# Expert FFN phase: chunk gathers issued ahead of scatters, per-parity scatter semaphores, weight remainders moved to the Vector engine

A Trainium2 kernel in raw Bass, reviewed for correctness before it was run.

## The reference

~~~python
import numpy as np
import jax
import jax.numpy as jnp
def _softmax(x, axis=-1):
    return jax.nn.softmax(x, axis=axis)
def _gelu(x):
    return jax.nn.gelu(x, approximate=True)
def _silu(x):
    return jax.nn.silu(x)
def _sigmoid(x):
    return jax.nn.sigmoid(x)
def _layernorm(x, axis=-1, eps=1e-05):
    m = jnp.mean(x, axis=axis, keepdims=True)
    v = jnp.var(x, axis=axis, keepdims=True)
    return (x - m) / jnp.sqrt(v + eps)
def _scatter_add(tgt, idx, src, axis=0):
    return tgt.at[idx].add(src)
def _segment_sum(src, seg, n):
    return jax.ops.segment_sum(src, seg, n)
kernel_name = 'mk_xattn_ffn_d1_seqx_r4_062af2'
def setup_inputs(seed: int=0):
    np.random.seed(seed)
    _w = jnp.asarray
    def _rec_inputs():
        import jax
        import jax.numpy as jnp
        _rk = jax.random.key(seed)
        x = -0.0002928 + 1 * jax.random.normal(jax.random.fold_in(_rk, 1), (2, 1024, 256), jnp.float32)
        _lenS = 1024 - jax.random.randint(jax.random.fold_in(_rk, 7), (2,), 0, max(1, 1024 // 4) + 1, jnp.int32)
        _lenS2 = 77 - jax.random.randint(jax.random.fold_in(_rk, 8), (2,), 0, max(1, 77 // 4) + 1, jnp.int32)
        _ctx_1024P = jax.random.normal(jax.random.fold_in(_rk, 11), (2, 16, 256), jnp.float32)
        _ctx_1024c = jax.random.dirichlet(jax.random.fold_in(_rk, 511), 0.3 * jnp.ones((16,), jnp.float32), (2, 77))
        _ctx_1024t = jnp.einsum('bsk,bkd->bsd', _ctx_1024c, _ctx_1024P)
        _ctx_1024t = _ctx_1024t * jax.lax.rsqrt(jnp.mean(jnp.square(_ctx_1024t)) + 1e-12) * 0.953939
        ctx_1024 = -1.39393e-06 + 0.999914 * (_ctx_1024t + 0.3 * jax.random.normal(jax.random.fold_in(_rk, 611), (2, 77, 256), jnp.float32))
        _validS = jnp.arange(1024)[None, :] < _lenS[:, None]
        _validS2 = jnp.arange(77)[None, :] < _lenS2[:, None]
        _causal = jnp.tril(jnp.ones((1024, 1024), dtype=bool))
        mask_1x1xSxS2_ik0 = jnp.where(jnp.broadcast_to(_validS2[0:1, None, None, :], (1, 1, 1024, 77)), 0, 1).astype(jnp.int32)
        return (x, ctx_1024, mask_1x1xSxS2_ik0)
    x, ctx_1024, mask_1x1xSxS2_ik0 = _rec_inputs()
    def _L0_xattn_setup():
        import jax, jax.numpy as jnp
        import numpy as np
        B, L, E, H = (2, 512, 256, 16)
        Dh = E // H
        key = jax.random.key(seed)
        ks = jax.random.split(key, 12)
        s = 0.02
        inp = {'x_q': jax.random.normal(ks[0], (B, L, E), jnp.float32), 'x_k': jax.random.normal(ks[1], (B, L, E), jnp.float32), 'x_v': jax.random.normal(ks[2], (B, L, E), jnp.float32), 'mask': jnp.tril(jnp.ones((L, L), jnp.int32))[None, None], 'Wq': jax.random.normal(ks[3], (E, E), jnp.float32) * s, 'bq': jnp.zeros((E,), jnp.float32), 'Wk': jax.random.normal(ks[4], (E, E), jnp.float32) * s, 'bk': jnp.zeros((E,), jnp.float32), 'Wv': jax.random.normal(ks[5], (E, E), jnp.float32) * s, 'bv': jnp.zeros((E,), jnp.float32), 'Wo': jax.random.normal(ks[6], (E, E), jnp.float32) * s, 'bo': jnp.zeros((E,), jnp.float32)}
        return inp
    _L0_xattn_all = _L0_xattn_setup()
    _L0_xattn_in = {k: v for k, v in _L0_xattn_all.items() if k in ('Wq', 'bq', 'Wk', 'bk', 'Wv', 'bv', 'Wo', 'bo')}
    del _L0_xattn_all
    def _L0_ffn_setup():
        import jax, jax.numpy as jnp
        import numpy as np
        B, S, D, H, E, K = (4, 512, 256, 1024, 8, 2)
        CAPACITY_FACTOR = 1.5
        C = int(CAPACITY_FACTOR * B * S * K / E)
        key = jax.random.key(seed)
        ks = jax.random.split(key, 6)
        x = jax.random.normal(ks[0], (B, S, D), dtype=jnp.float32)
        w_router = jax.random.normal(ks[1], (D, E), dtype=jnp.float32) * 0.02
        w1 = jax.random.normal(ks[2], (E, D, H), dtype=jnp.float32) * 0.02
        b1 = jnp.zeros((E, H), dtype=jnp.float32)
        w2 = jax.random.normal(ks[3], (E, H, D), dtype=jnp.float32) * 0.02
        b2 = jnp.zeros((E, D), dtype=jnp.float32)
        return {'x': x, 'w_router': w_router, 'w1': w1, 'b1': b1, 'w2': w2, 'b2': b2}
    _L0_ffn_all = _L0_ffn_setup()
    _L0_ffn_in = {k: v for k, v in _L0_ffn_all.items() if k in ('w_router', 'w1', 'b1', 'w2', 'b2')}
    del _L0_ffn_all
    return {'x': x, 'ctx_1024': ctx_1024, 'mask_1x1xSxS2_ik0': mask_1x1xSxS2_ik0, 'L0_xattn_Wq': _L0_xattn_in['Wq'], 'L0_xattn_bq': _L0_xattn_in['bq'], 'L0_xattn_Wk': _L0_xattn_in['Wk'], 'L0_xattn_bk': _L0_xattn_in['bk'], 'L0_xattn_Wv': _L0_xattn_in['Wv'], 'L0_xattn_bv': _L0_xattn_in['bv'], 'L0_xattn_Wo': _L0_xattn_in['Wo'], 'L0_xattn_bo': _L0_xattn_in['bo'], 'L0_ffn_w_router': _L0_ffn_in['w_router'], 'L0_ffn_w1': _L0_ffn_in['w1'], 'L0_ffn_b1': _L0_ffn_in['b1'], 'L0_ffn_w2': _L0_ffn_in['w2'], 'L0_ffn_b2': _L0_ffn_in['b2']}
def reference(x, ctx_1024, mask_1x1xSxS2_ik0, L0_xattn_Wq, L0_xattn_bq, L0_xattn_Wk, L0_xattn_bk, L0_xattn_Wv, L0_xattn_bv, L0_xattn_Wo, L0_xattn_bo, L0_ffn_w_router, L0_ffn_w1, L0_ffn_b1, L0_ffn_w2, L0_ffn_b2):
    import jax
    import jax.numpy as jnp
    def _L0_xattn_ref(x_q, x_k, x_v, mask, Wq, bq, Wk, bk, Wv, bv, Wo, bo):
        import jax, jax.numpy as jnp
        import numpy as np
        B, L, E, H = (2, 512, 256, 16)
        Dh = E // H
        N, Lq, _ = x_q.shape
        Lk = x_k.shape[1]
        q = (x_q @ Wq.T + bq).reshape(N, Lq, H, Dh).transpose(0, 2, 1, 3)
        k = (x_k @ Wk.T + bk).reshape(N, Lk, H, Dh).transpose(0, 2, 1, 3)
        v = (x_v @ Wv.T + bv).reshape(N, Lk, H, Dh).transpose(0, 2, 1, 3)
        scores = jnp.einsum('bhqd,bhkd->bhqk', q, k) / jnp.sqrt(jnp.float32(Dh))
        scores = jnp.where(mask == 0, jnp.float32(-1000000000.0), scores)
        attn = jax.nn.softmax(scores, axis=-1)
        out = jnp.einsum('bhqk,bhkd->bhqd', attn, v)
        out = out.transpose(0, 2, 1, 3).reshape(N, Lq, E)
        return out @ Wo.T + bo
    def _L0_ffn_ref(x, w_router, w1, b1, w2, b2):
        import jax, jax.numpy as jnp
        import numpy as np
        B, S, D, H, E, K = (4, 512, 256, 1024, 8, 2)
        CAPACITY_FACTOR = 1.5
        C = int(CAPACITY_FACTOR * B * S * K / E)
        Bs, Ss, Ds = x.shape
        N = Bs * Ss
        xf = x.reshape(N, Ds)
        logits = xf @ w_router
        probs = jax.nn.softmax(logits, axis=-1)
        gate, eidx = jax.lax.top_k(probs, K)
        gate = gate / jnp.sum(gate, axis=-1, keepdims=True)
        oh = jax.nn.one_hot(eidx, E, dtype=jnp.float32)
        ohf = oh.reshape(N * K, E)
        pos = jnp.cumsum(ohf, axis=0) - 1.0
        posk = jnp.sum(pos * ohf, axis=-1).reshape(N, K).astype(jnp.int32)
        keep = posk < C
        gate = gate * keep.astype(gate.dtype)
        e_flat = eidx.reshape(-1)
        p_flat = jnp.where(keep, posk, 0).reshape(-1)
        contrib = (xf[:, None, :] * keep[..., None].astype(xf.dtype)).reshape(N * K, Ds)
        expert_in = jnp.zeros((E, C, Ds), dtype=xf.dtype).at[e_flat, p_flat].add(contrib)
        h = jax.nn.relu(jnp.einsum('ecd,edh->ech', expert_in, w1) + b1[:, None, :])
        expert_out = jnp.einsum('ech,eho->eco', h, w2) + b2[:, None, :]
        tok = expert_out[e_flat, p_flat].reshape(N, K, -1)
        y = jnp.sum(tok * gate[..., None], axis=1)
        return y.reshape(Bs, Ss, -1)
    x = x + _L0_xattn_ref(_layernorm(x, axis=-1), ctx_1024, ctx_1024, mask_1x1xSxS2_ik0, L0_xattn_Wq, L0_xattn_bq, L0_xattn_Wk, L0_xattn_bk, L0_xattn_Wv, L0_xattn_bv, L0_xattn_Wo, L0_xattn_bo)
    x = x + _L0_ffn_ref(_layernorm(x, axis=-1), L0_ffn_w_router, L0_ffn_w1, L0_ffn_b1, L0_ffn_w2, L0_ffn_b2)
    return x
_drawn_inputs = setup_inputs
def setup_inputs(seed=0):
    import zlib
    import numpy as np
    out = dict(_drawn_inputs(seed))
    spreads = {'L0_xattn_bq': (0.0, 0.8),
     'L0_xattn_bk': (0.0, 0.8),
     'L0_xattn_bv': (0.0, 0.1),
     'L0_xattn_bo': (0.0, 0.1),
     'L0_ffn_b1': (0.0, 0.1),
     'L0_ffn_b2': (0.0, 0.1)}
    factors = {'L0_xattn_Wq': 8.0, 'L0_xattn_Wk': 7.331}
    for name, (base, spread) in spreads.items():
        noise = np.random.default_rng([zlib.crc32(name.encode()), seed]).standard_normal(out[name].shape)
        drawn = base * np.exp(spread * noise) if base else spread * noise
        out[name] = jnp.asarray(drawn.astype(out[name].dtype))
    for name, factor in factors.items():
        out[name] = (out[name] * factor).astype(out[name].dtype)
    return out
~~~

## The kernel before

This version passed the check below.

Parts that the change does not touch are left out, as marked.

~~~python
from contextlib import ExitStack
import concourse.bass as bass
from concourse import mybir
ALU = mybir.AluOpType
ACT = mybir.ActivationFunctionType
AX = mybir.AxisListType
F32 = mybir.dt.float32
F32R = mybir.dt.float32r
F16 = mybir.dt.float16
BF16 = mybir.dt.bfloat16
I32 = mybir.dt.int32
U32 = mybir.dt.uint32
P = 128
NEG = -1.0e30
EPS = 1e-5
class Count:
    def __init__(self, reg, scale=1, offset=0):
        self.reg, self.scale, self.offset = reg, scale, offset
    def __add__(self, n):
        return Count(self.reg, self.scale, self.offset + n)
    def __sub__(self, n):
        return self + -n
# ... lines 23 to 25 left out
def at(n):
# ... lines 27 to 29 left out
    return v + n.offset if n.offset else v
def later(n, first):
    return not isinstance(n, int) or n > first
def at_most(n, top):
    return max(0, min(n, top)) if isinstance(n, int) else n
def xattn_moe_kernel(nc, x, ctx_in, mask, Wq, bq, Wk, bk, Wv, bv, Wo, bo, w_router, w1, b1, w2, b2, out):
    NB, SQ, D = x.shape
    NK = ctx_in.shape[1]
    NE, _, HID = w1.shape
    NH = 16
    DH = D // NH
    KT = D // P
    MT = HID // P
    NTOK = NB * SQ
    NT = NTOK // P
    TPB = SQ // P
    G = 2
    GT = G * P
    NM = NT // G
    MPB = TPB // G
    HK = P // DH
    HU = 4
    UPT = NH // HU
    UPM = G * UPT
    CAP = int(1.5 * NTOK * 2 / NE)
    CH = 256
    CPE = CAP // CH
    NCH = NE * CPE
    SLOTS = NE * CAP
    VW = 3 * DH + 1
    UC = HU * NK
    KC = HK * NK
# ... lines 62 to 65 left out
    TOK, GATE, XW = D, D + 1, D + 2
    xe = nc.dram_tensor("expert_in", (SLOTS, XW), F32, kind="Internal").ap()
    xe_v = xe.rearrange("(c t p) d -> p c t d", t=G, p=P)
    with ExitStack() as es:
        def sb(name, shape, dt=F32):
            return es.enter_context(nc.sbuf_tensor(name, shape, dt))
        def sem(name):
            return es.enter_context(nc.semaphore(name))
# ... lines 74 to 95 left out
        rows_v = rows.rearrange("p t (k d) -> p t k d", k=2)
        wh = sb("wh", [P, 2, 2 * KT * HID], F32R)
        def early(i, flat=False):
            v = wh[:, 1, i * KT * D:(i + 1) * KT * D]
            return v if flat else v.rearrange("p (k d) -> p k d", k=KT)
        wqh, wql, woh, wol, qh, ql = (early(i) for i in range(6))
# ... lines 102 to 159 left out
        gd = sb("gd", [P, G])
        ge = sb("ge", [P, G])
        g1 = sb("g1", [P, G])
        gt = sb("gt", [P, G, 2])
        ctok = sb("ctok", [P, 2, G], I32)
        cgate = sb("cgate", [P, 2, G])
        wraw = sb("wraw", [P, 2 * KT * HID])
        wl = sb("wl", [P, 2, 2 * KT * HID], F32R)
        hh = sb("hh", [P, 2, MT * CH], F32R)
        hl = sb("hl", [P, 2, MT * CH], F32R)
        kbh = hh[:].rearrange("p a b -> p (a b)")[:, 0:NB * KT * KC].rearrange("p (b r c) -> p b r c", b=NB, r=KT)
        kbl = hl[:].rearrange("p a b -> p (a b)")[:, 0:NB * KT * KC].rearrange("p (b r c) -> p b r c", b=NB, r=KT)
        ps = es.enter_context(nc.psum_tensor("ps", [P, 8, 512], F32))
        SC, PT, PV, TR, QB, WB = 0, 2, 4, 5, 6, 7
        def bank(i, k):
            return ps[:, i, :].rearrange("p (a b) -> p a b", a=k)
        S = {n: sem(n) for n in (
            "const_ready", "const_step", "x_loaded", "w_loaded", "w2_loaded", "small_loaded", "b2_loaded", "bias_loaded", "kb_head", "kb_rest", "v_split", "mask_loaded",
            "pe_setup", "act_setup", "dve_setup", "mask_ready",
            "xT_ready", "q_ready", "sc_ready", "pt_ready", "pv_ready", "oT_ready", "wo_ready", "x2T_ready",
            "lg_ready", "pos_ready",
            "stat_step", "rstd_ready", "rstd2_ready", "xn_ready", "xT_split", "xT_rest", "q_split", "q_rest",
            "max_ready", "exp_ready",
            "pth_ready", "ptl_ready", "o_done", "oT_split", "oT_rest",
            "xbo_ready", "x1_ready", "stat2_step", "xn2_ready", "x2T_copied",
            "lg_copied", "top_ready", "tix_ready", "route_step", "oh_ready", "run_ready", "slot_ready", "pick_ready",
            "sk_ready", "scattered", "zero_done", "rows_ready", "osum_part", "vpart_step",
            "wraw_loaded0", "wraw_loaded1", "w_head", "w_rest", "xc_loaded0", "xc_loaded1", "fxT_ready", "fxT_head", "fxT_rest",
            "h_ready", "h_relu", "h_head", "h_rest", "y_ready", "y_copied",
            "gd_ready", "ge_ready", "gate_step", "gates_ready", "x1_stored", "acc_clear", "tags_ready", "acc_gathered",
            "fin_ready", "y_scattered",
        )}
        block = es.enter_context(nc.Block())
        def vpart(i):
            return vcat[:, :, :, i * DH:(i + 1) * DH]
        def vview(t_):
            return t_.rearrange("p (b h d) -> p b h d", b=NB, h=NH)
        def macro_loop(eng, body):
            body(0)
            body(1)
            with eng.Fori(2, NM - 2) as m:
                body(Count(m))
            body(NM - 2)
            body(NM - 1)
            body(NM)
            body(NM + 1)
        def wait_apart(eng):
            eng.nop(nofuse=True)
        def batch_of(m):
            return at(m) // MPB
        def parts(m):
            if not isinstance(m, int):
                return True, True, True, True, True
            return m < NM, m + 1 < NM, m + 2 < NM, 1 <= m <= NM, 2 <= m <= NM + 1
        def ending(m):
            return isinstance(m, int) and m >= NM
        @block.sync
        def _(sp):
            half = NT // 2
            sp.dma_start(wnat[:, 0], Wq.rearrange("(r p) d -> p r d", p=P)).then_inc(S["w_loaded"], 16)
            sp.dma_start(wnat[:, 1], Wk.rearrange("(r p) d -> p r d", p=P)).then_inc(S["w_loaded"], 16)
# ... lines 221 to 228 left out
            for i in range(SLOTS // P // 8):
                sp.dma_start(xz[:, i * 8 * XW:(i + 1) * 8 * XW].rearrange("p (r d) -> p r d", d=XW),
                             zrow[:].unsqueeze(1).to_broadcast([P, 8, XW])).then_inc(S["zero_done"], 16)
            def load_weights(e, half):
                if later(e, 0):
                    sp.wait_ge(S["w_head"], at(2 * e + half - 1))
                    sp.wait_ge(S["w_rest"], at(2 * e + half - 1))
                if half == 0:
                    sp.dma_start(wraw[:, 0:KT * HID].rearrange("p (k h) -> p k h", k=KT),
                                 w1[at(e)].rearrange("(k p) h -> p k h", p=P)).then_inc(S["wraw_loaded0"], 16)
                else:
                    sp.dma_start(wraw[:, KT * HID:].rearrange("p (k d) -> p k d", k=MT),
                                 w2[at(e)].rearrange("(k p) d -> p k d", p=P)).then_inc(S["wraw_loaded1"], 16)
            def load_chunk(c, par):
                if later(c, 1):
                    sp.wait_ge(S["fxT_ready"], at(c - 1))
                    sp.wait_ge(S["tags_ready"], at(c - 1))
# ... lines 246 to 251 left out
            for i in range(NM // 2):
                ts = slice(i * 2 * G, (i + 1) * 2 * G)
                sp.wait_ge(S["x1_ready"], 2 * (i + 1))
                sp.dma_start(out_v[:, ts], xs[:, ts]).then_inc(S["x1_stored"], 16)
            sp.wait_ge(S["scattered"], at(16 * 2 * NT))
            load_chunk(0, 0)
            load_chunk(1, 1)
            def pair(ep, last):
                for a in range(2):
                    e = ep * 2 + a
                    for j in range(CPE):
                        i = a * CPE + j
                        c = ep * (2 * CPE) + i
                        if not (last and i >= 2 * CPE - 2):
                            load_chunk(c + 2, i % 2)
                        if not last and j >= 1:
                            load_weights(e + 2, j - 1)
            pair(0, False)
            with sp.Fori(1, NE // 2 - 1) as ep:
                pair(Count(ep), False)
            pair(NE // 2 - 1, True)
        @block.gpsimd
        def _(pool):
            g = nc.gpsimd
            g.memset(zrow[:, 0:TOK], 0.0)
            g.memset(zrow[:, TOK:TOK + 1], float(NTOK))
            g.memset(zrow[:, GATE:GATE + 1], 0.0).then_inc(S["const_ready"], 1)
            g.memset(identf[:], 0.0)
# ... lines 280 to 310 left out
            def norm1(m):
                if later(m, 0):
                    pool.wait_ge(S["xT_ready"], at(m))
                inverse_std(mv, rstd, "stat_step", "rstd_ready", m)
                pool.wait_ge(S["rstd_ready"], at(2 * (m + 1)))
                wait_apart(pool)
                g.tensor_tensor(xn[:], xs[:, bass.ds(at(m * G), G), :], mv[:, :, 0:1].to_broadcast([P, G, D]),
                                ALU.subtract).then_inc(S["xn_ready"], 1)
                pool.wait_ge(S["xn_ready"], at(2 * m + 1))
                wait_apart(pool)
# ... lines 321 to 333 left out
            for b in range(NB):
                ins = g.tensor_tensor(vview(vrest[:, 0, :])[:, b], vview(vf)[:, b], vpart(0)[:, b], ALU.subtract)
            ins.then_inc(S["vpart_step"], 1)
            pool.wait_ge(S["vpart_step"], 3)
            for b in range(NB):
                ins = g.tensor_tensor(vview(vrest[:, 1, :])[:, b], vview(vrest[:, 0, :])[:, b], vpart(1)[:, b], ALU.subtract)
            ins.then_inc(S["vpart_step"], 1)
            blocks(1)
            pool.wait_ge(S["zero_done"], at(16 * (SLOTS // P // 8)))
            def body(m):
# ... lines 344 to 367 left out
                if units:
                    if later(m, 0):
                        pool.wait_ge(S["x1_ready"], at(m))
                        wait_apart(pool)
# ... lines 372 to 375 left out
                if slots:
                    pool.wait_ge(S["sk_ready"], at(n + 1))
                    pool.wait_ge(S["route_step"], at(base + 3))
                    wait_apart(pool)
                    g.tensor_tensor(pos[:], sk[:], eb[:], ALU.subtract).then_inc(S["route_step"], 1)
                    pool.wait_ge(S["route_step"], at(base + 4))
                    wait_apart(pool)
                    g.tensor_scalar(kp[:], pos[:], float(CAP), float(SLOTS), ALU.is_ge, ALU.mult).then_inc(S["route_step"], 1)
                    pool.wait_ge(S["gates_ready"], at(n + 1))
                    if ending(m):
                        pool.wait_ge(S["scattered"], n * (2 * G * 16))
                    wait_apart(pool)
                    g.tensor_copy(rows_v[:, :, :, TOK], tokid[:, bass.ds(at(n * G), G), :])
                    g.tensor_copy(rows_v[:, :, :, GATE], gt[:])
                    pool.wait_ge(S["route_step"], at(base + 5))
                    wait_apart(pool)
                    g.tensor_tensor(kp[:], kp[:], sk[:], ALU.add).then_inc(S["route_step"], 1)
                    pool.wait_ge(S["route_step"], at(base + 6))
                    wait_apart(pool)
                    g.tensor_copy(sidx[:], kp[:]).then_inc(S["route_step"], 1)
                    pool.wait_ge(S["route_step"], at(base + 7))
                    pool.wait_ge(S["rows_ready"], at(n + 1))
                    wait_apart(pool)
                    for t in range(G):
                        for k in range(2):
                            g.indirect_dma_start(xe, bass.IndirectOffsetOnAxis(ap=sidx[:, t, k:k + 1], axis=0),
                                                 rows[:, t, k * XW:(k + 1) * XW], None, bounds_check=SLOTS - 1,
                                                 oob_is_err=False).then_inc(S["scattered"], 16)
                    if not ending(m + 1):
                        pool.wait_ge(S["scattered"], at((n + 1) * (2 * G * 16)))
                if isinstance(m, int) and m == 1:
                    g.memset(acc, 0.0).then_inc(S["acc_clear"], 1)
                    rest(0, 0, 0)
                    rest(0, 0, 1)
            def rest(e, par, half):
                hs = slice(half * KT * HID, (half + 1) * KT * HID)
                pool.wait_ge(S["w_head"], at(2 * e + half + 1))
                wait_apart(pool)
                g.tensor_tensor(wl[:, par, hs], wraw[:, hs], wh[:, par, hs].bitcast(F32),
                                ALU.subtract).then_inc(S["w_rest"], 1)
            macro_loop(pool, body)
            def tags(c, par, half):
                pool.wait_ge(S["xc_loaded%d" % par], at((half + 1) * 16))
                wait_apart(pool)
                g.tensor_copy(ctok[:, par, :], xc[:, par, :, TOK])
                g.tensor_copy(cgate[:, par, :], xc[:, par, :, GATE]).then_inc(S["tags_ready"], 1)
            def gather(c, par):
                pool.wait_ge(S["tags_ready"], at(c + 1))
                wait_apart(pool)
                for t in range(G):
                    g.indirect_dma_start(acc[:, par, t, :], None, out_rows,
                                         bass.IndirectOffsetOnAxis(ap=ctok[:, par, t:t + 1], axis=0),
                                         bounds_check=NTOK - 1, oob_is_err=False).then_inc(S["acc_gathered"], 16)
            def scatter(c, par):
                pool.wait_ge(S["fin_ready"], at(c + 1))
                wait_apart(pool)
                for t in range(G):
                    g.indirect_dma_start(out_rows, bass.IndirectOffsetOnAxis(ap=ctok[:, par, t:t + 1], axis=0),
                                         yb[:, par, t, :], None,
                                         bounds_check=NTOK - 1, oob_is_err=False).then_inc(S["y_scattered"], 16)
                pool.wait_ge(S["y_scattered"], at((c + 1) * (G * 16)))
                wait_apart(pool)
            tags(0, 0, 0)
            pool.wait_ge(S["x1_stored"], 16 * (NM // 2))
            pool.wait_ge(S["acc_clear"], 1)
            gather(0, 0)
            def pair(ep, last):
                for aa in range(2):
                    for j in range(CPE):
                        i = aa * CPE + j
                        c = ep * (2 * CPE) + i
                        more = not (last and i == 2 * CPE - 1)
                        if more:
                            tags(c + 1, 1 - i % 2, ep * CPE + (i + 1) // 2)
                        if j >= 1 and not (last and aa == 1):
                            rest(ep * 2 + aa + 1, 1 - aa, j - 1)
                        scatter(c, i % 2)
                        if more:
                            gather(c + 1, 1 - i % 2)
            pair(0, False)
            with pool.Fori(1, NE // 2 - 1) as ep:
                pair(Count(ep), False)
            pair(NE // 2 - 1, True)
        @block.scalar
        def _(act):
            a = nc.scalar
            act.dma_start(xs[:, 0:2], x_v[:, 0:2]).then_inc(S["x_loaded"], 16)
            nb1 = NE * MT
            act.dma_start(brow[nb1:nb1 + KT, :], bq.rearrange("(m p) -> m p", p=P)).then_inc(S["bias_loaded"], 16)
            act.dma_start(brow[nb1 + KT:nb1 + 2 * KT, :], bk.rearrange("(m p) -> m p", p=P)).then_inc(S["bias_loaded"], 16)
            act.dma_start(mraw, mask_v).then_inc(S["mask_loaded"], 16)
            act.dma_start(brow[0:nb1, :], b1.rearrange("e (m p) -> (e m) p", p=P)).then_inc(S["bias_loaded"], 16)
            act.wait_ge(S["x_loaded"], 16)
            act.dma_start(xs[:, 2:NT], x_v[:, 2:NT]).then_inc(S["x_loaded"], 16)
            act.wait_ge(S["pe_setup"], 1)
            a.activation(wqh.rearrange("p k d -> p (k d)"), ps[:, 0, :], ACT.Copy).then_inc(S["act_setup"], 1)
            act.wait_ge(S["pe_setup"], 2)
            a.activation(wkT.rearrange("p k d -> p (k d)"), ps[:, 1, :], ACT.Copy).then_inc(S["act_setup"], 1)
            act.wait_ge(S["pe_setup"], 3)
            a.activation(cT[:].rearrange("p k d -> p (k d)"), ps[:, 2, 0:KT * NB * NK], ACT.Copy).then_inc(S["act_setup"], 1)
            def split_xT(m):
                act.wait_ge(S["xT_ready"], at(m + 1))
                if later(m, 0):
                    act.wait_ge(S["q_ready"], at(m))
                a.activation(xTh[:, 0, :], ps[:, TR, :], ACT.Copy).then_inc(S["xT_split"], 1)
            def split_q(m, t):
                act.wait_ge(S["q_ready"], at(m + 1))
                if later(m, 0):
                    act.wait_ge(S["sc_ready"], at(UPM * (m - 1) + UPT * (t + 1)))
                if t == 1:
                    act.wait_ge(S["q_rest"], at(2 * m + 1))
                for r in range(KT):
                    ins = a.activation(qh[:, r, t * P:(t + 1) * P], bank(QB, KT)[:, r, t * P:(t + 1) * P], ACT.Identity,
                                       bias=bcol[:, nb1 + r:nb1 + r + 1])
                ins.then_inc(S["q_split"], 1)
            def exp(m, j, par):
                u = UPM * m + j
                act.wait_ge(S["max_ready"], at(u + 1))
                if later(u, 1):
                    act.wait_ge(S["pt_ready"], at(u - 1))
                for h in range(HU):
                    hs = slice(h * NK, (h + 1) * NK)
                    ins = a.activation(pb[:, par, hs], ps[:, SC + par, hs], ACT.Exp, bias=nmx[:, par, h:h + 1])
                ins.then_inc(S["exp_ready"], 1)
            def split_oT(m, t):
                act.wait_ge(S["oT_ready"], at(2 * m + t + 1))
                if later(m, 0):
                    act.wait_ge(S["wo_ready"], at(m))
                o3 = oTh.rearrange("p (k c) -> p k c", k=KT)
                a.activation(o3[:, :, t * P:(t + 1) * P], bank(TR, KT)[:, :, t * P:(t + 1) * P],
                             ACT.Copy).then_inc(S["oT_split"], 1)
            def head_pt(u, par):
                act.wait_ge(S["pt_ready"], at(u + 1))
                if later(u, 1):
                    act.wait_ge(S["pv_ready"], at(u - 1))
                a.activation(pth[:, par, :], ps[0:NK, PT + par, :], ACT.Copy).then_inc(S["pth_ready"], 1)
# ... lines 512 to 528 left out
            def body(m):
                units, qn, pre, tail, slots = parts(m)
                for j in range(UPM):
# ... lines 532 to 549 left out
                    if j == 5 and slots:
                        n = m - 2
                        act.wait_ge(S["xn2_ready"], at(2 * (n + 1)))
                        if ending(m):
                            act.wait_ge(S["scattered"], n * (2 * G * 16))
                        else:
                            act.wait_ge(S["route_step"], at(7 * n + 1))
# ... lines 557 to 562 left out
                    if isinstance(m, int) and m == 1 and j in (2, 5):
                        head(0, 0, j // 3)
            def head(e, par, half):
                act.wait_ge(S["wraw_loaded%d" % half], at(16 * (e + 1)))
                if later(e, 1):
                    if half == 0:
                        act.wait_ge(S["h_ready"], at((e - 1) * (CPE * MT // 2)))
                    else:
                        act.wait_ge(S["y_ready"], at((e - 1) * CPE))
                hs = slice(half * KT * HID, (half + 1) * KT * HID)
                a.activation(wh[:, par, hs], wraw[:, hs], ACT.Copy).then_inc(S["w_head"], 1)
            macro_loop(act, body)
            def ffn_xT(c, par):
                act.wait_ge(S["fxT_ready"], at(c + 1))
                a.activation(xTh[:, par, :], ps[:, 6, :], ACT.Copy).then_inc(S["fxT_head"], 1)
            def ffn_h(e, c, par):
                for i in range(MT // 2):
                    act.wait_ge(S["h_ready"], at(c * (MT // 2) + i + 1))
                    if later(c * (MT // 2) + i, 1):
                        act.wait_ge(S["h_rest"], at(c * (MT // 2) + i - 1))
                        wait_apart(act)
# ... lines 584 to 594 left out
            ffn_xT(1, 1)
            def pair(ep, last):
                for aa in range(2):
                    for j in range(CPE):
# ... lines 599 to 611 left out
        def _(dve):
# ... lines 613 to 632 left out
            def rest_xT(m):
# ... lines 634 to 636 left out
                v.tensor_tensor(xTl[:, 0, :], ps[:, TR, :], xTh[:, 0, :].bitcast(F32),
                                ALU.subtract).then_inc(S["xT_rest"], 1)
            def rest_q(m, t):
                dve.wait_ge(S["q_split"], at(2 * m + t + 1))
# ... lines 641 to 650 left out
            def rest_oT(m, t):
                dve.wait_ge(S["oT_split"], at(2 * m + t + 1))
                ts = slice(t * P, (t + 1) * P)
                v.tensor_tensor(oTl.rearrange("p (k c) -> p k c", k=KT)[:, :, ts], bank(TR, KT)[:, :, ts],
                                oTh.bitcast(F32).rearrange("p (k c) -> p k c", k=KT)[:, :, ts],
                                ALU.subtract).then_inc(S["oT_rest"], 1)
            def rest_pt(u, par):
                dve.wait_ge(S["pth_ready"], at(u + 1))
                v.tensor_tensor(ptl[:, par, :], ps[0:NK, PT + par, :], pth[:, par, :],
                                ALU.subtract).then_inc(S["ptl_ready"], 1)
            def sum_o(u):
                dve.wait_ge(S["pv_ready"], at(u + 1))
# ... lines 663 to 679 left out
            v.tensor_tensor(wql.rearrange("p k d -> p (k d)"), ps[:, 0, :],
                            wqh.rearrange("p k d -> p (k d)").bitcast(F32), ALU.subtract).then_inc(S["dve_setup"], 1)
            stats1(1)
            rest_xT(0)
# ... lines 684 to 691 left out
            dve.wait_ge(S["dve_setup"], 3)
            v.tensor_tensor(ktl[:], ktf[:], kth[:].bitcast(F32), ALU.subtract).then_inc(S["dve_setup"], 1)
            dve.wait_ge(S["const_ready"], 2)
            def blocks(b):
# ... lines 696 to 709 left out
            v.tensor_tensor(wol.rearrange("p k d -> p (k d)"), ps[:, WB, :],
                            woh.rearrange("p k d -> p (k d)").bitcast(F32), ALU.subtract).then_inc(S["dve_setup"], 1)
            maximum(1, 1)
            def slot_values(n, bk_):
# ... lines 714 to 723 left out
            def route(n):
# ... lines 725 to 730 left out
                dve.wait_ge(S["top_ready"], at(2 * (n + 1)))
                v.tensor_tensor(gd[:], top[:, :, 1], top[:, :, 0], ALU.subtract).then_inc(S["gd_ready"], 1)
                for t in range(G):
                    ins = v.max_index(tix[:, t, :], top[:, t, :], lg[:, t, :])
# ... lines 735 to 742 left out
            def body(m):
                units, qn, pre, tail, slots = parts(m)
                for j in range(UPM):
# ... lines 746 to 764 left out
                    if j == 4 and qn:
                        rest_q(m + 1, 0)
                    if j == 4 and slots and not ending(m):
                        slot_values(m - 2, WB)
                    if j == 5 and slots and not tail:
                        slot_values(m - 2, SC)
                    if j == 6 and slots:
# ... lines 772 to 783 left out
                        dve.wait_ge(S["wo_ready"], at(m))
                        dve.wait_ge(S["xbo_ready"], at(m))
                        v.tensor_tensor(xs[:, bass.ds(at(n * G), G), :], bank(WB, G), xbo[:], ALU.add).then_inc(S["x1_ready"], 1)
                        if ending(m):
                            slot_values(m - 2, SC)
                        dve.wait_ge(S["x1_ready"], at(m))
                        wait_apart(dve)
                        stats(lambda t: xs[:, at(n * G + t), :], st2, mv2, "stat2_step", n)
                    if j == 7 and tail:
                        n = m - 1
                        dve.wait_ge(S["rstd2_ready"], at(2 * m))
                        if later(n, 0):
                            dve.wait_ge(S["rows_ready"], at(n))
                            dve.wait_ge(S["x2T_ready"], at(n))
                        for t in range(G):
                            v.tensor_scalar(xn2[:, t, :], xs[:, at(n * G + t), :], mv2[:, t, 0:1],
                                            rstd2[:, t:t + 1], ALU.subtract, ALU.mult).then_inc(S["xn2_ready"], 1)
                    if j == 7 and qn:
                        rest_q(m + 1, 1)
            macro_loop(dve, body)
            def ffn_xT(c, par):
                dve.wait_ge(S["fxT_head"], at(c + 1))
                v.tensor_tensor(xTl[:, par, :], ps[:, 6, :], xTh[:, par, :].bitcast(F32),
                                ALU.subtract).then_inc(S["fxT_rest"], 1)
            def ffn_h(c, par):
                for i in range(MT // 2):
                    dve.wait_ge(S["h_head"], at(c * (MT // 2) + i + 1))
                    v.tensor_tensor(hl[:, par, 2 * i * CH:2 * (i + 1) * CH], hf[:, i % 2, :],
                                    hh[:, par, 2 * i * CH:2 * (i + 1) * CH].bitcast(F32),
                                    ALU.subtract).then_inc(S["h_rest"], 1)
            def ffn_y(e, c, par):
                dve.wait_ge(S["y_ready"], at(c + 1))
                if later(c, 1):
                    dve.wait_ge(S["y_scattered"], at((c - 1) * (G * 16)))
                v.tensor_tensor(yb[:, par], ps[:, 4 + par, :].rearrange("p (t d) -> p t d", t=G),
                                b2_b[:, at(e), :].unsqueeze(1).to_broadcast([P, G, D]), ALU.add).then_inc(S["y_copied"], 1)
                dve.wait_ge(S["y_copied"], at(c + 1))
                dve.wait_ge(S["tags_ready"], at(c + 1))
                dve.wait_ge(S["acc_gathered"], at((c + 1) * (G * 16)))
                for t in range(G):
                    ins = v.scalar_tensor_tensor(out=yb[:, par, t, :], in0=yb[:, par, t, :], scalar=cgate[:, par, t:t + 1],
                                                 in1=acc[:, par, t, :], op0=ALU.mult, op1=ALU.add)
                ins.then_inc(S["fin_ready"], 1)
            ffn_xT(0, 0)
            ffn_h(0, 0)
            ffn_xT(1, 1)
            dve.wait_ge(S["b2_loaded"], 16)
            def pair(ep, last):
                for aa in range(2):
                    for j in range(CPE):
                        i = aa * CPE + j
                        c = ep * (2 * CPE) + i
                        if not (last and i == 2 * CPE - 1):
                            ffn_h(c + 1, 1 - i % 2)
                        if not (last and i >= 2 * CPE - 2):
                            ffn_xT(c + 2, i % 2)
                        ffn_y(ep * 2 + aa, c, i % 2)
            pair(0, False)
            with dve.Fori(1, NE // 2 - 1) as ep:
                pair(Count(ep), False)
            pair(NE // 2 - 1, True)
        @block.tensor
        def _(pe):
            T = nc.tensor
            def mm3(dst, sh, sl, mh, ml, first, last):
                T.matmul(dst, sh, mh, start=first, stop=False)
                T.matmul(dst, sh, ml, start=False, stop=False)
                return T.matmul(dst, sl, mh, start=False, stop=last)
            pe.wait_ge(S["const_ready"], 2)
            def turn_weight(w, b):
                for k in range(KT):
                    for r in range(KT):
                        ins = T.transpose(ps[:, b, k * D + r * P:k * D + (r + 1) * P],
                                          wnat[:, w, r, k * P:(k + 1) * P], identf[:])
                ins.then_inc(S["pe_setup"], 1)
            pe.wait_ge(S["w_loaded"], at(16 * 3))
            turn_weight(0, 0)
            turn_weight(1, 1)
            for k in range(KT):
                for b in range(NB):
                    ins = T.transpose(ps[:, 2, (k * NB + b) * NK:(k * NB + b + 1) * NK],
                                      cnat[:, b, k * P:(k + 1) * P], identf[0:NK, 0:NK])
            ins.then_inc(S["pe_setup"], 1)
            def bias_rows():
                nrow = NE * MT + 2 * KT
                pe.wait_ge(S["bias_loaded"], at(16 * 3))
                T.transpose(ps[:, 4, 0:nrow], brow[:], identf[0:nrow, 0:nrow]).then_inc(S["pe_setup"], 1)
# ... lines 871 to 890 left out
            def turn_xn(m):
                pe.wait_ge(S["xn_ready"], at(2 * (m + 1)))
                if later(m, 1):
                    pe.wait_ge(S["oT_rest"], at(2 * m - 3))
                if later(m, 2):
                    pe.wait_ge(S["x2T_copied"], at(m - 2))
                turn_macro(lambda t: xn[:, t, :], "xT_ready")
# ... lines 898 to 902 left out
            def project_q(m):
                pe.wait_ge(S["xT_rest"], at(m + 1))
                if later(m, 2):
                    pe.wait_ge(S["lg_copied"], at(m - 2))
                if later(m, 0):
                    pe.wait_ge(S["q_rest"], at(2 * m))
                for r in range(KT):
                    for k in range(KT):
                        ks = slice(k * GT, (k + 1) * GT)
                        rs = slice(r * P, (r + 1) * P)
                        ins = mm3(bank(QB, KT)[:, r, :], wqh[:, k, rs], wql[:, k, rs], xTh[:, 0, ks], xTl[:, 0, ks],
                                  k == 0, k == KT - 1)
                ins.then_inc(S["q_ready"], 1)
            def scores(m, j, par):
                t, quarter = j // UPT, j % UPT
                r, half = quarter * HU // HK, quarter % (HK // HU)
                if j % UPT == 0:
                    pe.wait_ge(S["q_rest"], at(2 * m + t + 1))
                if later(UPM * m + j, 1):
                    pe.wait_ge(S["exp_ready"], at(UPM * m + j - 1))
                ts = slice(t * P, (t + 1) * P)
                cs = slice(half * UC, (half + 1) * UC)
                b = batch_of(m)
                dst = ps[:, SC + par, 0:UC]
                T.matmul(dst, identb[:], mb[:, at(m * G + t), :].unsqueeze(1).to_broadcast([P, HU, NK]),
                         start=True, stop=False)
                mm3(dst, qh[:, r, ts], ql[:, r, ts], kbh[:, b, r, cs], kbl[:, b, r, cs],
                    False, True).then_inc(S["sc_ready"], 1)
            def turn_p(u, par):
                pe.wait_ge(S["exp_ready"], at(u + 1))
                if later(u, 1):
                    pe.wait_ge(S["ptl_ready"], at(u - 1))
                for h in range(HU):
                    ins = T.transpose(ps[0:NK, PT + par, h * P:(h + 1) * P], pb[:, par, h * NK:(h + 1) * NK], identf[:])
                ins.then_inc(S["pt_ready"], 1)
            def times_v(m, j, par):
                u = UPM * m + j
                pe.wait_ge(S["ptl_ready"], at(u + 1))
                if later(u, 0):
                    pe.wait_ge(S["osum_part"], at(2 * u))
                b = batch_of(m)
                for h in range(HU):
                    dst = ps[:, PV, h * VW:(h + 1) * VW]
                    rhs = vcat[:, b, (j % UPT) * HU + h, :]
                    T.matmul(dst, pth[:, par, h * P:(h + 1) * P], rhs, start=True, stop=False)
                    ins = T.matmul(dst, ptl[:, par, h * P:(h + 1) * P], rhs, start=False, stop=True)
                ins.then_inc(S["pv_ready"], 1)
            def logits(n):
# ... lines 951 to 958 left out
            def positions(n, bk_):
                pe.wait_ge(S["run_ready"], at(n + 1))
                for t in range(G):
                    dst = ps[:, bk_, t * NE:(t + 1) * NE]
                    T.matmul(dst, before[:], ohs[:, t, :], start=True, stop=False)
                    ins = T.matmul(dst, onesb[:], run[:, t, :], start=False, stop=True)
                ins.then_inc(S["pos_ready"], 1)
            project_k()
# ... lines 967 to 1037 left out
            macro_loop(pe, body)
            def turn_x(c, par, half):
                pe.wait_ge(S["xc_loaded%d" % par], at((half + 1) * 16))
                if later(c, 0):
                    pe.wait_ge(S["fxT_rest"], at(c))
# ... lines 1043 to 1047 left out
            def hidden(e, c, par, epar, first_of_expert):
                pe.wait_ge(S["fxT_rest"], at(c + 1))
                if first_of_expert:
                    pe.wait_ge(S["w_rest"], at(2 * e + 1))
                for i in range(MT // 2):
                    if later(c, 0):
# ... lines 1054 to 1061 left out
            def output(e, c, par, epar, first_of_expert):
                pe.wait_ge(S["h_rest"], at((c + 1) * (MT // 2)))
                if first_of_expert:
                    pe.wait_ge(S["w_rest"], at(2 * e + 2))
                if later(c, 1):
                    pe.wait_ge(S["y_copied"], at(c - 1))
# ... lines 1068 to 1076 left out
            turn_x(1, 1, 0)
            def pair(ep, last):
                for aa in range(2):
                    for j in range(CPE):
# ... lines 1081 to 1091 left out
_INS = ["x", "ctx_1024", "mask_1x1xSxS2_ik0", "L0_xattn_Wq", "L0_xattn_bq", "L0_xattn_Wk", "L0_xattn_bk",
        "L0_xattn_Wv", "L0_xattn_bv", "L0_xattn_Wo", "L0_xattn_bo", "L0_ffn_w_router", "L0_ffn_w1", "L0_ffn_b1",
        "L0_ffn_w2", "L0_ffn_b2"]
def kernel(**inputs):
# ... lines 1096 to 1100 left out
    for name in _INS:
        a = np.ascontiguousarray(inputs[name])
        arrays[f"in_{name}"] = a
        args.append(nc.dram_tensor(f"in_{name}", a.shape, mybir.dt.from_np(a.dtype), kind="ExternalInput").ap())
    out = nc.dram_tensor("out_0", inputs["x"].shape, F32, kind="ExternalOutput").ap()
# ... lines 1106 to 1109 left out
~~~

## The change

The change overlaps the read-modify-write of output rows in the expert phase. Inside one expert a token appears at most once, so the next chunk's gather can be issued before the current chunk's scatter; all scatters are drained only at an expert boundary. Scatter completion is counted on one semaphore per chunk parity. The subtraction that forms `wl` for experts 1 to 7 moves from GpSimd to the Vector engine, leaving GpSimd free for indirect DMA.

~~~diff
--- before.py
+++ after.py
@@ -186,9 +186,9 @@
             "sk_ready", "scattered", "zero_done", "rows_ready", "osum_part", "vpart_step",
             "wraw_loaded0", "wraw_loaded1", "w_head", "w_rest", "xc_loaded0", "xc_loaded1", "fxT_ready", "fxT_head", "fxT_rest",
             "h_ready", "h_relu", "h_head", "h_rest", "y_ready", "y_copied",
             "gd_ready", "ge_ready", "gate_step", "gates_ready", "x1_stored", "acc_clear", "tags_ready", "acc_gathered",
-            "fin_ready", "y_scattered",
+            "fin_ready", "y_scattered0", "y_scattered1",
         )}
         block = es.enter_context(nc.Block())
         def vpart(i):
             return vcat[:, :, :, i * DH:(i + 1) * DH]
@@ -404,22 +404,23 @@
                     if not ending(m + 1):
                         pool.wait_ge(S["scattered"], at((n + 1) * (2 * G * 16)))
                 if isinstance(m, int) and m == 1:
                     g.memset(acc, 0.0).then_inc(S["acc_clear"], 1)
-                    rest(0, 0, 0)
-                    rest(0, 0, 1)
-            def rest(e, par, half):
-                hs = slice(half * KT * HID, (half + 1) * KT * HID)
-                pool.wait_ge(S["w_head"], at(2 * e + half + 1))
-                wait_apart(pool)
-                g.tensor_tensor(wl[:, par, hs], wraw[:, hs], wh[:, par, hs].bitcast(F32),
-                                ALU.subtract).then_inc(S["w_rest"], 1)
+                    for half in range(2):
+                        hs = slice(half * KT * HID, (half + 1) * KT * HID)
+                        pool.wait_ge(S["w_head"], half + 1)
+                        g.tensor_tensor(wl[:, 0, hs], wraw[:, hs], wh[:, 0, hs].bitcast(F32),
+                                        ALU.subtract).then_inc(S["w_rest"], 1)
             macro_loop(pool, body)
             def tags(c, par, half):
                 pool.wait_ge(S["xc_loaded%d" % par], at((half + 1) * 16))
+                if later(c, 1):
+                    scattered(par, half)
                 wait_apart(pool)
                 g.tensor_copy(ctok[:, par, :], xc[:, par, :, TOK])
                 g.tensor_copy(cgate[:, par, :], xc[:, par, :, GATE]).then_inc(S["tags_ready"], 1)
+            def scattered(par, n):
+                pool.wait_ge(S["y_scattered%d" % par], at(n * (G * 16)))
             def gather(c, par):
                 pool.wait_ge(S["tags_ready"], at(c + 1))
                 wait_apart(pool)
                 for t in range(G):
@@ -431,11 +432,9 @@
                 wait_apart(pool)
                 for t in range(G):
                     g.indirect_dma_start(out_rows, bass.IndirectOffsetOnAxis(ap=ctok[:, par, t:t + 1], axis=0),
                                          yb[:, par, t, :], None,
-                                         bounds_check=NTOK - 1, oob_is_err=False).then_inc(S["y_scattered"], 16)
-                pool.wait_ge(S["y_scattered"], at((c + 1) * (G * 16)))
-                wait_apart(pool)
+                                         bounds_check=NTOK - 1, oob_is_err=False).then_inc(S["y_scattered%d" % par], 16)
             tags(0, 0, 0)
             pool.wait_ge(S["x1_stored"], 16 * (NM // 2))
             pool.wait_ge(S["acc_clear"], 1)
             gather(0, 0)
@@ -443,20 +442,26 @@
                 for aa in range(2):
                     for j in range(CPE):
                         i = aa * CPE + j
                         c = ep * (2 * CPE) + i
+                        half = ep * CPE + (i + 1) // 2
                         more = not (last and i == 2 * CPE - 1)
                         if more:
-                            tags(c + 1, 1 - i % 2, ep * CPE + (i + 1) // 2)
-                        if j >= 1 and not (last and aa == 1):
-                            rest(ep * 2 + aa + 1, 1 - aa, j - 1)
+                            tags(c + 1, 1 - i % 2, half)
+                        if j < CPE - 1:
+                            gather(c + 1, 1 - i % 2)
                         scatter(c, i % 2)
-                        if more:
+                        if j == CPE - 1 and more:
+                            scattered(0, ep * CPE + i // 2 + 1)
+                            scattered(1, ep * CPE + (i + 1) // 2)
+                            wait_apart(pool)
                             gather(c + 1, 1 - i % 2)
             pair(0, False)
             with pool.Fori(1, NE // 2 - 1) as ep:
                 pair(Count(ep), False)
             pair(NE // 2 - 1, True)
+            scattered(0, (NCH + 1) // 2)
+            scattered(1, NCH // 2)
         @block.scalar
         def _(act):
             a = nc.scalar
             act.dma_start(xs[:, 0:2], x_v[:, 0:2]).then_inc(S["x_loaded"], 16)
@@ -810,12 +815,17 @@
                     dve.wait_ge(S["h_head"], at(c * (MT // 2) + i + 1))
                     v.tensor_tensor(hl[:, par, 2 * i * CH:2 * (i + 1) * CH], hf[:, i % 2, :],
                                     hh[:, par, 2 * i * CH:2 * (i + 1) * CH].bitcast(F32),
                                     ALU.subtract).then_inc(S["h_rest"], 1)
-            def ffn_y(e, c, par):
+            def rest(e, par, half):
+                hs = slice(half * KT * HID, (half + 1) * KT * HID)
+                dve.wait_ge(S["w_head"], at(2 * e + half + 1))
+                v.tensor_tensor(wl[:, par, hs], wraw[:, hs], wh[:, par, hs].bitcast(F32),
+                                ALU.subtract).then_inc(S["w_rest"], 1)
+            def ffn_y(e, c, par, half):
                 dve.wait_ge(S["y_ready"], at(c + 1))
                 if later(c, 1):
-                    dve.wait_ge(S["y_scattered"], at((c - 1) * (G * 16)))
+                    dve.wait_ge(S["y_scattered%d" % par], at(half * (G * 16)))
                 v.tensor_tensor(yb[:, par], ps[:, 4 + par, :].rearrange("p (t d) -> p t d", t=G),
                                 b2_b[:, at(e), :].unsqueeze(1).to_broadcast([P, G, D]), ALU.add).then_inc(S["y_copied"], 1)
                 dve.wait_ge(S["y_copied"], at(c + 1))
                 dve.wait_ge(S["tags_ready"], at(c + 1))
@@ -836,9 +846,11 @@
                         if not (last and i == 2 * CPE - 1):
                             ffn_h(c + 1, 1 - i % 2)
                         if not (last and i >= 2 * CPE - 2):
                             ffn_xT(c + 2, i % 2)
-                        ffn_y(ep * 2 + aa, c, i % 2)
+                        if j < 2 and not (last and aa == 1):
+                            rest(ep * 2 + aa + 1, 1 - aa, j)
+                        ffn_y(ep * 2 + aa, c, i % 2, ep * CPE + i // 2)
             pair(0, False)
             with dve.Fori(1, NE // 2 - 1) as ep:
                 pair(Count(ep), False)
             pair(NE // 2 - 1, True)
~~~

## The check

The check is the build for the chip, then a run in the instruction-level simulator with its race detector on. The run must end, and the outputs must be finite and agree with the reference within bounds. The ways it can end:

A. it passes
B. a data race: two accesses to the same memory (SBUF, PSUM or DRAM) that nothing orders, a PSUM bank conflict among them
C. a semaphore race: a wait that different increments can meet, or an increment or clear that is not ordered with a wait and can change what the wait sees
D. deadlock or hang: instructions wait on each other for ever, whether the build finds the cycle, the simulator stops, or the run times out
E. NaN or inf turns up in an output or on the way
F. wrong values: finite, but they differ from the reference by more than the check allows
G. a read of memory that was never written or still holds another tile's data, or an access out of bounds
H. the build refuses the kernel: no space, an operand or instruction that the hardware rules do not allow, or a check of the builder such as low-precision accumulation
I. the chip stops the program with an error

## The review, before the run

Sizes: CAP = 768, CPE = 3, NCH = 24, G = 2. Each chunk therefore adds 2·16 = 32 to a gather or scatter semaphore.

**`acc_gathered` (least trusted).** `gather` still increments one shared semaphore. The Vector engine waits with `dve.wait_ge(S["acc_gathered"], at((c + 1) * (G * 16)))`.
- Before, `gather(c + 1)` followed the wait for `scatter(c)`. That scatter followed `fin_ready` ≥ c+1, which followed `acc_gathered` ≥ 32(c+1). Only one chunk's gathers were ever in flight.
- Now GpSimd runs `gather(0)`, `tags(1)`, `gather(1)`, `scatter(0)`. `tags(1)` waits only for `xc_loaded1` ≥ 16, because `later(1, 1)` is false. `gather(1)` then waits only for `tags_ready` ≥ 2.
- Nothing waits for `acc_gathered` ≥ 32 before `gather(1)` is issued. Four DMAs worth 64 are outstanding when `ffn_y(0)` waits for 32, so one DMA from each gather, or a mix of partial counts, can meet it.
- `tags(2)` waits for `scatter(0)`, which proves `gather(0)` landed.
- Sharing the GpSimd queue does not help. The Trainium skill's DMA page says completions on one queue are not ordered, and asks for one semaphore per in-flight slot.
- Some other places in the kernel follow that rule: `xc_loaded0/1`, `wraw_loaded0/1`, the `x_loaded` wait before the second load, and now `y_scattered0/1`. `acc_gathered` did not get the same split.

**`y_scattered0/1`.** `tags(c+1)` waits for (c+1)//2 chunks of its parity, which is every one issued so far. `ffn_y` waits for c//2, and `scatter(c)` cannot be issued until `fin_ready` follows. At i = 2 the waits are 3ep+2 and 3ep+1; at i = 5 they are 3ep+3 on both. The final waits are 12 and 12. All match, and no two chunks of one parity overlap.

**Buffers.** `ctok`, `cgate` and `acc` of a parity are rewritten after `scatter(c-1)` has landed, and that scatter waited for `fin_ready` ≥ c. `yb` is rewritten after its scatter. All are safe. `acc` is cleared first and guarded by `acc_clear`, so skipped rows hold finite data.

**DRAM rows.** Top-2 picks distinct experts, so rows of chunks in one expert are disjoint. Empty slots carry NTOK and are dropped by `bounds_check`. Crossing experts, both parities are drained before `gather`. A detector that took the whole tensor for every indirect DMA could object to `gather(c+1)` beside `scatter(c)`. The earlier version already had two scatters into `out_rows` in flight, and it passed. This would also arise after the first doubtful `acc_gathered` wait.

**`w_rest` with two producers.** GpSimd makes counts 1 and 2, the Vector engine 3 onward. `load_weights(1, 1)`, which must sit in the omitted part because `pair` starts at expert 2, waits for `w_rest` ≥ 2 on SP. SP then loads chunk 0, which feeds the Vector engine's FFN work. The two producers are ordered.

**`wl`, `wh`, `wraw`.** `head(e)` waits for expert e−2's `h_ready` or `y_ready` before `w_head`, so `rest` overwrites `wl` after its readers. SP reloads `wraw` after `w_rest` ≥ 2e+half−1. Both are correct.

**Deadlock.** `rest(e+1, ·, j)` at j < 2 needs ACT to run `head` at the same j. That code is not shown. If ACT did it one trip later, after `ffn_h`, ACT would stall on `h_rest` behind the Vector engine's `w_head` wait. The new condition looks like a mirror of ACT's. Given that, SP's loads at j = 1 and 2 need only the preceding trip's `rest`, so there is no cycle.

**Numerics, shapes, build.** The subtraction is the same operation on another engine. Dropping `wait_apart` in the inlined loop leaves the `w_head` wait itself intact.

Chances: A 0.12, B 0.10, C 0.67, D 0.06, E 0.01, F 0.02, G 0.01, H 0.01, I 0.00.

Forecast: C

## The result

The version failed with a semaphore race.

~~~text
SemaphoreRace: DVE (I-3378) waits for semaphore $182 acc_gathered >= 32, which can be met by Pool (I-694) (incremented it to 16), Pool (I-697) (incremented it to 32) and also by Pool (I-706) (incremented it to 48), Pool (I-709) (incremented it to 64): on hardware the wait may pass after either.
~~~

## The repair

A later version passed the same check. Against the failing version:

~~~diff
--- before.py
+++ after.py
@@ -180,19 +180,19 @@
             "lg_ready", "pos_ready",
             "stat_step", "rstd_ready", "rstd2_ready", "xn_ready", "xT_split", "xT_rest", "q_split", "q_rest",
             "max_ready", "exp_ready",
             "pth_ready", "ptl_ready", "o_done", "oT_split", "oT_rest",
             "xbo_ready", "x1_ready", "stat2_step", "xn2_ready", "x2T_copied",
             "lg_copied", "top_ready", "tix_ready", "route_step", "oh_ready", "run_ready", "slot_ready", "pick_ready",
             "sk_ready", "scattered", "zero_done", "rows_ready", "osum_part", "vpart_step",
             "wraw_loaded0", "wraw_loaded1", "w_head", "w_rest", "xc_loaded0", "xc_loaded1", "fxT_ready", "fxT_head", "fxT_rest",
             "h_ready", "h_relu", "h_head", "h_rest", "y_ready", "y_copied",
-            "gd_ready", "ge_ready", "gate_step", "gates_ready", "x1_stored", "acc_clear", "tags_ready", "acc_gathered",
+            "gd_ready", "ge_ready", "gate_step", "gates_ready", "x1_stored", "acc_clear", "tags_ready", "acc_gathered0", "acc_gathered1",
             "fin_ready", "y_scattered0", "y_scattered1",
         )}
         block = es.enter_context(nc.Block())
         def vpart(i):
             return vcat[:, :, :, i * DH:(i + 1) * DH]
         def vview(t_):
             return t_.rearrange("p (b h d) -> p b h d", b=NB, h=NH)
         def macro_loop(eng, body):
             body(0)
@@ -420,19 +420,19 @@
                 g.tensor_copy(cgate[:, par, :], xc[:, par, :, GATE]).then_inc(S["tags_ready"], 1)
             def scattered(par, n):
                 pool.wait_ge(S["y_scattered%d" % par], at(n * (G * 16)))
             def gather(c, par):
                 pool.wait_ge(S["tags_ready"], at(c + 1))
                 wait_apart(pool)
                 for t in range(G):
                     g.indirect_dma_start(acc[:, par, t, :], None, out_rows,
                                          bass.IndirectOffsetOnAxis(ap=ctok[:, par, t:t + 1], axis=0),
-                                         bounds_check=NTOK - 1, oob_is_err=False).then_inc(S["acc_gathered"], 16)
+                                         bounds_check=NTOK - 1, oob_is_err=False).then_inc(S["acc_gathered%d" % par], 16)
             def scatter(c, par):
                 pool.wait_ge(S["fin_ready"], at(c + 1))
                 wait_apart(pool)
                 for t in range(G):
                     g.indirect_dma_start(out_rows, bass.IndirectOffsetOnAxis(ap=ctok[:, par, t:t + 1], axis=0),
                                          yb[:, par, t, :], None,
                                          bounds_check=NTOK - 1, oob_is_err=False).then_inc(S["y_scattered%d" % par], 16)
             tags(0, 0, 0)
             pool.wait_ge(S["x1_stored"], 16 * (NM // 2))
@@ -823,19 +823,19 @@
                                 ALU.subtract).then_inc(S["w_rest"], 1)
             def ffn_y(e, c, par, half):
                 dve.wait_ge(S["y_ready"], at(c + 1))
                 if later(c, 1):
                     dve.wait_ge(S["y_scattered%d" % par], at(half * (G * 16)))
                 v.tensor_tensor(yb[:, par], ps[:, 4 + par, :].rearrange("p (t d) -> p t d", t=G),
                                 b2_b[:, at(e), :].unsqueeze(1).to_broadcast([P, G, D]), ALU.add).then_inc(S["y_copied"], 1)
                 dve.wait_ge(S["y_copied"], at(c + 1))
                 dve.wait_ge(S["tags_ready"], at(c + 1))
-                dve.wait_ge(S["acc_gathered"], at((c + 1) * (G * 16)))
+                dve.wait_ge(S["acc_gathered%d" % par], at((half + 1) * (G * 16)))
                 for t in range(G):
                     ins = v.scalar_tensor_tensor(out=yb[:, par, t, :], in0=yb[:, par, t, :], scalar=cgate[:, par, t:t + 1],
                                                  in1=acc[:, par, t, :], op0=ALU.mult, op1=ALU.add)
                 ins.then_inc(S["fin_ready"], 1)
             ffn_xT(0, 0)
             ffn_h(0, 0)
             ffn_xT(1, 1)
             dve.wait_ge(S["b2_loaded"], 16)
             def pair(ep, last):
~~~

## Why

**The fault.** `acc_gathered` counted the gathers of all chunks. The change lets two chunks' gathers be in flight together, but leaves them on that one count.

Each `gather` issues G = 2 indirect DMAs, and each ends in `.then_inc(S["acc_gathered"], 16)`, so a chunk adds 32. The Vector engine's test is `dve.wait_ge(S["acc_gathered"], at((c + 1) * (G * 16)))`. For chunk 0 it waits for 32.

In the earlier version that count was enough. `scatter(c)` ended with a wait on `y_scattered`, and `gather(c + 1)` came after it. `scatter(c)` itself waited for `fin_ready` ≥ c+1, which the Vector engine raised only after its `acc_gathered` wait for chunk c. No increment of chunk c+1 could come before that wait was over.

The change removes the wait at the end of `scatter` and adds, before `scatter(c, i % 2)`:

`if j < CPE - 1: gather(c + 1, 1 - i % 2)`

GpSimd's order at the start is now `tags(0)`, `gather(0)`, `tags(1)`, `gather(1)`, `scatter(0)`. `tags(1)` skips its scatter wait, because `later(c, 1)` is false for c = 1. `gather(1)` then waits only for `tags_ready` ≥ 2, which GpSimd raises itself. Nothing before it waits for `gather(0)` to land.

Only `gather` increments this semaphore, so the tool's four Pool instructions can be counted out. The ones that reach 16 and 32 are the two DMAs of `gather(0)`. The ones that reach 48 and 64 are the two of `gather(1)`. Up to 64 can arrive while `ffn_y` of chunk 0 waits for 32, and completions need not come in issue order. Increments of `gather(1)` can therefore make up part of the 32.

By the same code, the waits at j = 0 of every expert are ambiguous, 8 of 24. At j = 2 the next gather follows the drain of both scatter semaphores, so that wait is safe. The tool printed only the one message.

**The repair.** It has three edits, and all belong to the cure:

- The semaphore becomes `acc_gathered0` and `acc_gathered1`.
- `gather` increments `S["acc_gathered%d" % par]`.
- `ffn_y` waits for `at((half + 1) * (G * 16))` on its parity, with `half` = `ep * CPE + i // 2`.

The threshold is right. Chunk c = 6·ep + i is number c//2 = 3·ep + i//2 of its parity, counted from zero, so half + 1 chunks have been gathered once it lands. Chunk 0 waits for 32 on semaphore 0 and chunk 1 for 32 on semaphore 1. The last chunk of each parity waits for 12·32 = 384.

Neighbouring chunks no longer share a count. The next gather of the same parity, `gather(c + 2)`, follows `tags(c + 2)`, which waits through `scattered(par, half)` for `scatter(c)`. That scatter follows `fin_ready`, and so follows the Vector engine's gather wait for chunk c. One gather per semaphore is outstanding at a time.

This cures the ordering and does not merely silence the check, because a met count now proves that chunk's two DMAs have landed. The early gather is kept.

The repair leaves alone the split `y_scattered0/1`, the move of `rest` to the Vector engine, the expert-boundary drain and the final `scattered` waits. That version passed, so none of them fails this check.

## On a chip

Yes, it can do harm on a chip: the Vector engine could read `acc` before chunk c's rows have all landed, add zeros or an earlier chunk's rows instead, and the scatter would write the wrong sum over the output row. This rests on the code and on the Trainium skill's DMA page, which says that two in-flight DMAs sharing a semaphore can satisfy the earlier one's wait early and reports stale reads on trn2. No chip run of this kernel is shown.

## The review in hindsight

The forecast was right. The deciding step was to lay out GpSimd's order as `gather(0)`, `tags(1)`, `gather(1)`, `scatter(0)`, and then ask what held the second gather back: "`gather(1)` then waits only for `tags_ready` ≥ 2". From there the arithmetic, 64 outstanding against a wait for 32, is exactly the tool's 16, 32, 48 and 64.

Comparing with the earlier version also helped. It showed that the old chain from scatter to `fin_ready` to the gather wait was what had made one semaphore enough.

Noting that `y_scattered` had been split by parity while `acc_gathered` had not pointed straight at the repair that was made.

The deadlock question was closed only by a guess about ACT lines that are left out. The repaired version keeps that order and passed, so the guess did no harm.

## What to carry to other kernels

When a change removes a completion wait so that two DMAs or chunks overlap, list every semaphore those DMAs increment, not only the one whose wait was removed. For each, add up all the increments that may have been issued, from the start, before a wait is met, leaving out those whose issuer already knew that the counted ones had landed; if they exceed its threshold, other transfers can help to meet it. Give each in-flight slot its own semaphore, count the threshold per slot, and check that the slot's next transfer is issued only after the previous wait has passed.
